# A change to a kernel

A Trainium2 kernel in raw Bass. Each change is traced through the code before it is run; then its result is given, and at the end why.

## The inputs

From the reference program:

~~~python
kernel_name = 'mk_seq_preln_d4_jaxref_r8_d32b67'
~~~

The reference program's inputs, by name, type and shape:

~~~text
L0_attn_hidden_states: float32 [2, 1024, 128]
L0_attn_w_attn: float32 [128, 384]
L0_attn_b_attn: float32 [384]
L0_attn_w_proj: float32 [128, 128]
L0_attn_b_proj: float32 [128]
L0_ffn_w_gate: int32 [384, 128]
L0_ffn_w_up: int32 [384, 128]
L0_ffn_w_down: int32 [128, 384]
L1_attn_Wq: float32 [128, 128]
L1_attn_bq: float32 [128]
L1_attn_Wk: float32 [128, 128]
L1_attn_bk: float32 [128]
L1_attn_Wv: float32 [128, 128]
L1_attn_bv: float32 [128]
L1_ffn_base_W: float32 [128, 128]
L1_ffn_base_b: float32 [128]
L1_ffn_shared_A: float32 [16, 128]
L1_ffn_shared_B: float32 [128, 16]
L1_ffn_routed_A: float32 [6, 16, 128]
L1_ffn_routed_B: float32 [6, 128, 16]
L1_ffn_router_W: float32 [6, 128]
L1_ffn_router_b: float32 [6]
L2_attn_Wq: float32 [128, 128]
L2_attn_bq: float32 [128]
L2_attn_Wk: float32 [128, 128]
L2_attn_bk: float32 [128]
L2_attn_Wv: float32 [128, 128]
L2_attn_bv: float32 [128]
L2_attn_Wo: float32 [128, 128]
L2_attn_bo: float32 [128]
L2_ffn_gate_w: float32 [128, 8]
L2_ffn_w1: float32 [8, 128, 256]
L2_ffn_b1: float32 [8, 256]
L2_ffn_w2: float32 [8, 256, 128]
L2_ffn_b2: float32 [8, 128]
L2_ffn_ln_g: float32 [8, 128]
L2_ffn_ln_b: float32 [8, 128]
L3_attn_W_qkv: float32 [128, 3072]
L3_attn_RF: float32 [16, 64, 64]
L3_attn_W_out: float32 [1024, 128]
L3_attn_b_out: float32 [128]
L3_ffn_gate_w: float32 [8, 128]
L3_ffn_w1: float32 [8, 512, 128]
L3_ffn_w2: float32 [8, 128, 512]
L3_ffn_w3: float32 [8, 512, 128]
~~~

## The kernel

This version passes the check below. Parts that the changes do not touch are left out, as marked.

~~~python
import collections
import itertools
from contextlib import ExitStack
import numpy as np
import concourse.bass as bass
from concourse import mybir
F32 = mybir.dt.float32
BF16 = mybir.dt.bfloat16
F32R = mybir.dt.float32r
I32 = mybir.dt.int32
ALU = mybir.AluOpType
ACT = mybir.ActivationFunctionType
AX = mybir.AxisListType
P = 128
B, S, D = 2, 1024, 128
T = B * S
NT = T // P
CH = 512
NC = T // CH
TPC = CH // P
LN_EPS = 1e-5
class Part:
    def __init__(self, ready, tensor=None, vector=None, scalar=None, gpsimd=None, sync=None,
                 before_norm=None, bias=None, early=True):
        self.ready, self.before_norm, self.bias, self.early = ready, before_norm or {}, bias, early
        self.tensor, self.vector, self.scalar, self.gpsimd, self.sync = tensor, vector, scalar, gpsimd, sync
class Norm:
    def __init__(self, nc, m, k, before, biased, counted):
        self.nc, self.m, self.k, self.before, self.biased, self.counted = nc, m, k, before, biased, counted
# ... lines 30 to 37 left out
    def split_xnT(self):
        self.split = tuple(self.m.rounded.take(name, [P, T], F32R) for name in ("x_high", "x_low"))
        self.m.splits += 1
        return self.split
# ... lines 42 to 78 left out
    def gpsimd(self, pool, bias):
# ... lines 80 to 82 left out
        for c in range(NC):
            ts = slice(c * TPC, (c + 1) * TPC)
# ... lines 85 to 88 left out
        for c in range(NC):
            if self.split:
                cs = slice(c * CH, (c + 1) * CH)
                high, low = self.split
                pool.wait_ge(m.x_high_set, self.split_value(c))
                nc.gpsimd.tensor_tensor(low[:, cs], m.xnT[:, cs], high[:, cs].bitcast(F32), ALU.subtract).then_inc(m.x_low_set, 1)
# ... lines 95 to 122 left out
    def copy_xnT(self, act, c):
        nc, m = self.nc, self.m
        while self.copied < min(c + 1, NC):
            n = self.copied
            act.wait_ge(m.ln_turned, self.value(n))
            nc.scalar.activation(m.xnT[:, n * CH:(n + 1) * CH], m.ps[:, self.banks[n % len(self.banks)], :], ACT.Copy).then_inc(m.ln_xnT, 1)
            if self.split:
                act.wait_ge(m.ln_xnT, self.value(n))
                nc.scalar.activation(self.split[0][:, n * CH:(n + 1) * CH], m.xnT[:, n * CH:(n + 1) * CH], ACT.Copy).then_inc(m.x_high_set, 1)
            self.copied += 1
def l0_attn(nc, m, A, sem, sb, norm):
    H, HD, PAD, GH = 16, 8, 32, 4
# ... lines 135 to 137 left out
    QC = S // CH
# ... lines 139 to 143 left out
    SCALE = HD ** -0.5
    BUFS, RING, LAG = 3, 6, 3
    sb("rounded", [P, 2 * S + P])
    m.rounded.fresh()
    log_high, log_low = (m.rounded.take(f"l0a_log_{n}", [P, S], F32R) for n in ("high", "low"))
    identr = m.rounded.take("l0a_identr", [P, P], F32R)
# ... lines 150 to 155 left out
    before = sb("l0a_before", [P, 2, P], BF16)
    parts = sb("l0a_parts", [P, 3, 2, 2 * CH], BF16)
# ... lines 158 to 166 left out
    ring = sb("l0a_ring", [P, RING - 1, GH, CH])
    numT = sb("l0a_numT", [P, 2, CH])
# ... lines 169 to 174 left out
    w_in, w_all = norm.loads(7)
# ... lines 176 to 189 left out
    PIECES = [piece for r in range(QC) for piece in
              [("diagonal", r, pair, 0) for pair in range(2)] +
              [("behind", i, pair, j) for i in range(r * TPC, (r + 1) * TPC) for pair in range(2) for j in range((i + 1) * P, S, CH)]]
    NP = len(PIECES)
    def probs(g):
        i = g % RING
        return m.xnT[:, :].rearrange("p (h n) -> p h n", h=GH) if i == 0 else ring[:, i - 1, :, :]
    def width(n):
        qc, kt = GROUPS[n]
        return min(CH, P * (kt + 1) - CH * qc)
    def piece_width(n):
        kind, _, _, j = PIECES[n]
        return CH if kind == "diagonal" else min(CH, S - j)
# ... lines 203 to 288 left out
    def sync(sp):
# ... lines 290 to 300 left out
        for c in range(NC):
            for j in range(2):
                sp.wait_ge(low_set, 2 * c + j + 1)
                for part, slot, step, n in RUNS[j]:
                    dst = scratch[j, slot:slot + step * (n - 1) + 1:step, :, c * CH:(c + 1) * CH].rearrange("s f t -> f s t")
                    src = parts[:, part, j, c % 2 * CH:(c % 2 + 1) * CH].unsqueeze(1).broadcast_to([P, n, CH])
# ... lines 307 to 332 left out
    def weight_at(n):
        qc, kt = GROUPS[n]
        return CH * qc - P * kt + S - P
# ... lines 336 to 344 left out
    def gpsimd(pool):
        pool.wait_ge(w_in, w_all)
        nc.gpsimd.tensor_scalar(logw[:, :], weight[:, :], 1e-30, None, ALU.max).then_inc(log_steps, 1)
        pool.wait_ge(log_steps, 2)
        nc.gpsimd.tensor_scalar(logw[:, :], logw[:, :], 1 / SCALE, None, ALU.mult).then_inc(log_steps, 1)
# ... lines 350 to 359 left out
    def tensor(pe):
        pe.wait_ge(w_in, w_all)
        for c in range(NC):
            norm.wait_xnT(pe, c)
            for j in range(2):
# ... lines 365 to 367 left out
                nc.tensor.matmul(m.ps[:, n % 4, :], w[:, j, :], m.xnT[:, c * CH:(c + 1) * CH], start=True, stop=True).then_inc(p_mm, 1)
            if c:
                pe.wait_ge(v_set, c)
            for t in range(c * TPC, (c + 1) * TPC):
                mm = nc.tensor.matmul(m.ps[:, 4, t % TPC * P:(t % TPC + 1) * P], m.xnT[:, t * P:(t + 1) * P], w[:, 2, :], start=True, stop=True)
# ... lines 373 to 380 left out
        def scores_by_query(u, n):
# ... lines 382 to 388 left out
            if kind == "diagonal":
                for e in range(2):
                    nc.tensor.matmul(m.ps[:, bank + e, :], identb[:, :], before[:, 0, :].unsqueeze(1).broadcast_to([P, TPC, P]),
                                     start=True, stop=False, skip_group_check=True)
                for i in range(TPC):
                    b = slice((at * TPC + i) * P, (at * TPC + i + 1) * P)
                    for e in range(2):
                        rows = slice(HALF * e, HALF * e + STACKED)
                        mm = nc.tensor.matmul(m.ps[:, bank + e, i * P:(i + 1) * P], qs[rows, u % BUFS, pair, b], ks[rows, u % BUFS, pair, b],
                                              start=False, stop=True, skip_group_check=True)
            else:
                wd = piece_width(n)
                for e in range(2):
                    rows = slice(HALF * e, HALF * e + STACKED)
# ... lines 403 to 411 left out
        def scores_by_key(u, at):
# ... lines 413 to 421 left out
            for e in range(2):
                rows = slice(HALF * e, HALF * e + LONG)
                bank = free_bank((h, e))
                mm = nc.tensor.matmul(m.ps[:, bank, 0:wd], ks[rows, u % BUFS, p, kt * P:(kt + 1) * P],
                                      qs[rows, u % BUFS, p, CH * qc:CH * qc + wd], start=True, stop=not (with_mask or with_log), skip_group_check=True)
                if not (with_mask or with_log):
                    mm.then_inc(s_mm, 1)
            if with_log:
                pe.wait_ge(log_steps, 7)
                for e in range(2):
                    nc.tensor.matmul(m.ps[:, BANK[h, e], 0:wd], identr, log_high[:, off:off + wd], start=False, stop=False, skip_group_check=True)
                    nc.tensor.matmul(m.ps[:, BANK[h, e], 0:wd], identr, log_low[:, off:off + wd], start=False, stop=True,
                                     skip_group_check=True).then_inc(s_mm, 1)
            if with_mask:
                for e in range(2):
                    nc.tensor.matmul(m.ps[:, BANK[h, e], wd - P:wd], identb[:, :], before[:, 1, :], start=False, stop=True,
                                     skip_group_check=True).then_inc(s_mm, 1)
        def times_v(u, n):
# ... lines 440 to 451 left out
            for h in range(GH):
                mm = nc.tensor.matmul(m.ps[PAD * h:PAD * h + HD + 1, 7, 0:wd], vones[:, b * TB + kt, u % G * GH + h, :],
                                      probs(u * NG + n)[:, h, 0:wd], start=(kt == TB - 1), stop=(n == LAST[qc]), skip_group_check=True)
# ... lines 455 to 477 left out
    def scalar(act):
        def high(n):
            cs = slice(n // 2 % 2 * CH, (n // 2 % 2 + 1) * CH)
# ... lines 481 to 484 left out
            nc.scalar.activation(parts[:, 0, n % 2, cs], m.ps[:, n % 4, :], ACT.Identity, bias=bqk[:, n % 2:n % 2 + 1]).then_inc(high_set, 1)
        def mid(n):
            cs = slice(n // 2 % 2 * CH, (n // 2 % 2 + 1) * CH)
            act.wait_ge(rest_set, n + 1)
            nc.scalar.activation(parts[:, 1, n % 2, cs], rest[:, n % 2, :], ACT.Copy).then_inc(mid_set, 1)
# ... lines 490 to 498 left out
        nc.scalar.activation(identr, m.ident[:, :], ACT.Copy)
        act.wait_ge(log_steps, 5)
        nc.scalar.activation(log_high, logw[:, :], ACT.Copy).then_inc(log_steps, 1)
        def exp(u, at):
# ... lines 503 to 508 left out
            for e in range(2):
                act.wait_ge(s_mm, 2 * h + e + 1)
                nc.scalar.activation(probs(g)[:, 2 * p + e, 0:wd], m.ps[:, BANK[h, e], 0:wd], ACT.Exp, scale=SCALE).then_inc(exps, 1)
        def take_numerators(u, qc):
# ... lines 513 to 516 left out
            nc.scalar.activation(numT[:, k % 2, :], m.ps[:, 7, :], ACT.Copy).then_inc(num_out, 1)
        def take_maxima(u, _):
            act.wait_ge(n_turned, u + 1)
            bank = m.ps[:, BANK["turn_max", u, 0], :].bitcast(BF16)
            nc.scalar.activation(mrows[:, u % 2, :], bank[0:GH * 3, :], ACT.Copy).then_inc(mrows_set, 1)
# ... lines 522 to 525 left out
        for c in range(NC):
# ... lines 527 to 529 left out
            nc.scalar.activation(oT, m.ps[:, c, :], ACT.Copy).then_inc(oT_set, 1)
    def vector(dve, after):
        def left_of_high(n):
            c = n // 2
            cs = slice(c % 2 * CH, (c % 2 + 1) * CH)
# ... lines 535 to 537 left out
            nc.vector.scalar_tensor_tensor(out=rest[:, n % 2, :], in0=m.ps[:, n % 4, :], scalar=bqk[:, n % 2:n % 2 + 1],
                                           in1=parts[:, 0, n % 2, cs], op0=ALU.add, op1=ALU.subtract).then_inc(rest_set, 1)
        left_of_high(0)
        for n in range(2 * NC):
            c = n // 2
            cs = slice(c % 2 * CH, (c % 2 + 1) * CH)
# ... lines 544 to 551 left out
            nc.vector.tensor_tensor(parts[:, 2, n % 2, cs], rest[:, n % 2, :], parts[:, 1, n % 2, cs], ALU.subtract).then_inc(low_set, 1)
# ... lines 553 to 556 left out
        def maximum(u, n):
# ... lines 558 to 560 left out
            heads = slice(2 * pair, 2 * pair + 2)
# ... lines 562 to 564 left out
            else:
                out, scores = negmax[:, u % 2, 1 + (j - (at + 1) * P) // CH, heads, at], m.ps[:, bank:bank + 2, 0:piece_width(n)]
# ... lines 567 to 594 left out
                                    turned[:, :, :, 0:HD], r.unsqueeze(3).broadcast_to([P, TPC, GH, HD]), ALU.mult).then_inc(o_set, 1)
        do = {"max": maximum, "split": split_maxima, "divide": divide}
        for what, u, n in schedule():
            if what in do:
                do[what](u, n)
        for c in range(NC):
            dve.wait_ge(y_mm, c + 1)
            dve.wait_ge(m.biased, norm.biased_value(c))
            xs = m.x[:, c * TPC:(c + 1) * TPC, :]
            nc.vector.tensor_tensor(xs, m.ps[:, c, :].rearrange("p (j d) -> p j d", d=D), xs, ALU.add).then_inc(x_done, 1)
            after(dve, c)
    m.spent += [(p_mm, 2 * NC), (high_set, 2 * NC), (rest_set, 2 * NC), (mid_set, 2 * NC), (low_set, 2 * NC), (v_mm, NC), (v_set, NC),
                (a_mm, NP * UNITS), (max_set, NP * UNITS), (nparts_set, UNITS), (n_turned, UNITS), (mrows_set, UNITS),
                (s_mm, 2 * HALVES * UNITS), (weighed, POOL_COUNT[-1]), (pv_mm, NG * UNITS), (num_out, QC * UNITS),
                (num_turned, QC * UNITS), (rec_set, QC * UNITS), (o_set, QC * UNITS), (o_turned, NC), (oT_set, NC), (y_mm, NC), (v_ones, 1),
                (cleared, 1), (nsplit, 5 * UNITS), (tails_in, 16 * 2 * BUFS), (log_steps, 7)]
    m.spent += [(stack_in[n], STACK * len(range(n, UNITS, BUFS))) for n in range(BUFS)]
    m.spent += [(mrows_in[n], 16 * GH * len(range(n, UNITS, BUFS))) for n in range(BUFS)]
    return Part([(x_done, norm.done(c)) for c in range(NC)], tensor=tensor, vector=vector, scalar=scalar, gpsimd=gpsimd, sync=sync,
                before_norm={"gpsimd": set_ones}, bias="L0_attn_b_proj")
def l0_ffn(nc, m, A, sem, sb, norm):
# ... lines 616 to 645 stand in the diff
            for f in range(FT):
# ... lines 647 to 655 stand in the diff
                down(c - 1)
        down(NC - 1)
    def scalar(act):
# ... lines 659 to 665 stand in the diff
            xs = m.x[:, c * TPC:(c + 1) * TPC, :]
            nc.vector.tensor_tensor(xs, m.ps[:, 4 + c % 2, :].rearrange("p (j d) -> p j d", d=D), xs, ALU.add).then_inc(x_done, 1)
            after(dve, c)
        for c in range(NC):
            for f in range(FT):
                s = c * FT + f
                dve.wait_ge(up_done, 2 * s + 2)
                dve.wait_ge(sg_done, s + 1)
                nc.vector.tensor_tensor(hT[:, c % 2, f, :], m.ps[:, 2 * (s % 2) + 1, :], sg[:, s % 2, :], ALU.mult).then_inc(h_done, 1)
            if c:
# ... lines 676 to 686 stand in the diff
    bcol = sb("l1a_bcol", [P, 2])
    bwide = sb("l1a_bwide", [P, 2, P])
    bias = sb("l1a_bias", [P, 5, D])
    kv0 = sb("l1a_kv0", [P, HB, 2, D])
    qkv1 = sb("l1a_qkv1", [P, HB, 3, D])
    prod = sb("l1a_prod", [P, 2, TPC * D])
    sc = sb("l1a_sc", [P, 2, TPC * H])
    mx, tot = sb("l1a_mx", [P, TPC * H]), sb("l1a_tot", [P, TPC * H])
    ex = sb("l1a_ex", [P, 2, TPC * H])
    w_in, w_all = norm.loads(8)
    widened, rot_mm, rot_set = sem("l1a_widened"), sem("l1a_rot_mm"), sem("l1a_rot_set")
    mm_done = sem("l1a_mm_done")
    taken = sem("l1a_taken")
    step, exps, x_done = sem("l1a_step"), sem("l1a_exps"), sem("l1a_x_done")
    ORDER = [t for half in range(2) for pos in range(2) for t in range(pos * HB + half * TPC, pos * HB + half * TPC + TPC)]
    def sync(sp):
        sp.dma_start(wqk[:, :, :], A["L1_attn_wqk"]).then_inc(w_in, 16)
        sp.dma_start(rope[:, :], A["L1_attn_rope"]).then_inc(w_in, 16)
        sp.dma_start(w[:, 0:2, :], A["L1_attn_wkvT"]).then_inc(w_in, 16)
        sp.dma_start(w[:, 4, :], A["L1_attn_wkvT"][:, 1, :]).then_inc(w_in, 16)
# ... lines 707 to 710 left out
    def widen(dve):
        dve.wait_ge(w_in, w_all)
        for j in range(2):
            ins = nc.vector.tensor_copy(bwide[:, j, :], bcol[:, j:j + 1].broadcast_to([P, P]))
        ins.then_inc(widened, 1)
    def rotate(pe):
        pe.wait_ge(w_in, w_all)
# ... lines 718 to 722 left out
    def take_rotated(act):
        act.wait_ge(rot_mm, 1)
        nc.scalar.activation(w[:, 2:4, :].rearrange("p a b -> p (a b)"), m.ps[:, 0, 0:2 * P], ACT.Copy)
        nc.scalar.activation(bias[:, 2:4, :].rearrange("p a b -> p (a b)"), m.ps[:, 0, 2 * P:4 * P], ACT.Copy).then_inc(rot_set, 1)
    def tensor(pe):
        pe.wait_ge(rot_set, 1)
        for n, t in enumerate(ORDER):
# ... lines 730 to 734 left out
            nc.tensor.matmul(m.ps[:, n % 4, 0:width], m.xnT[:, t * P:(t + 1) * P], cols, start=True, stop=True).then_inc(mm_done, 1)
    def scalar(act):
        norm.copy_xnT(act, NC - 1)
        for half in range(2):
            act.wait_ge(step, STEPS * half + 4)
            nc.scalar.activation(ex[:, :, :], sc[:, :, :], ACT.Exp, scale=SCALE).then_inc(exps, 1)
    STEPS = 11
    def vector(dve, after):
# ... lines 743 to 752 left out
        for half in range(2):
            dve.wait_ge(taken, 8 * half + 8)
            hs = slice(half * TPC, (half + 1) * TPC)
# ... lines 756 to 766 left out
            x1 = m.x[:, HB + half * TPC:HB + (half + 1) * TPC, :]
            nc.vector.scalar_tensor_tensor(out=x0, in0=v0, scalar=0.5, in1=x0, op0=ALU.mult, op1=ALU.add).then_inc(x_done, 1)
            after(dve, half)
            dve.wait_ge(exps, half + 1)
# ... lines 771 to 780 left out
            assert count[0] == STEPS * (half + 1)
        after(dve, 2)
        after(dve, 3)
    return Part([(x_done, 1), (x_done, 2), (step, STEPS), (step, 2 * STEPS)], tensor=tensor, vector=vector, scalar=scalar, sync=sync,
                before_norm={"vector": widen, "tensor": rotate, "scalar": take_rotated})
def l1_ffn(nc, m, A, sem, sb, norm):
    E, R = 6, 16
# ... lines 788 to 798 left out
    hT = sb("l1f_hT", [HID, 2, CH])
    w_in, w_all = norm.loads(4)
# ... lines 801 to 808 left out
    def tensor(pe):
        pe.wait_ge(w_in, w_all)
        for c in range(NC):
            norm.wait_xnT(pe, c)
            for j in range(TPC):
                t = c * TPC + j
                mm = nc.tensor.matmul(m.ps[:, c, j * W:(j + 1) * W], m.xnT[:, t * P:(t + 1) * P], wa[:, :], start=True, stop=True)
            mm.then_inc(h_mm, 1)
        norm.wait_xnT(pe, NC - 1)
        for c in range(NC + 1):
# ... lines 819 to 825 left out
            if c:
# ... lines 827 to 830 left out
                for j in range(TPC):
                    t = b * TPC + j
                    y = m.ps[:, 6 + b % 2, j * P:(j + 1) * P]
                    nc.tensor.matmul(y, m.xnT[:, t * P:(t + 1) * P], base[:, :], start=(j == 0), stop=False, skip_group_check=True)
                    mm = nc.tensor.matmul(y, hT[:, b % 2, j * P:(j + 1) * P], wb[:, :], start=False, stop=True, skip_group_check=True)
                mm.then_inc(y_mm, 1)
    def scalar(act):
# ... lines 838 to 840 left out
        for c in range(NC):
# ... lines 842 to 844 left out
            nc.scalar.activation(hT[:, c % 2, :], m.ps[0:HID, 4 + c % 2, :], ACT.Copy).then_inc(hT_set, 1)
    STEP_D = 3 + RANK_STEPS
    def vector(dve, after):
# ... lines 848 to 854 left out
        dve.wait_ge(w_in, w_all)
        hview = lambda c: m.ps[:, c, 0:TPC * W].rearrange("p (j w) -> p j w", w=W)
        for c in range(NC):
            dve.wait_ge(h_mm, c + 1)
            ts = slice(c * TPC, (c + 1) * TPC)
# ... lines 860 to 877 left out
        for c in range(NC):
            ts = slice(c * TPC, (c + 1) * TPC)
# ... lines 880 to 892 left out
def l2_attn(nc, m, A, sem, sb, norm):
    H, HD = 16, 8
# ... lines 895 to 906 left out
    low, expd = (early[:, n * 2 * CH:(n + 1) * 2 * CH].rearrange("p (a b) -> p a b", a=2) for n in range(2))
    pos = sb("l2a_pos", [P, 2, CH])
    phi = sb("l2a_phi", [P, 2, T])
# ... lines 910 to 917 left out
    oT = sb("l2a_oT", [P, CH])
    norm.bias_late = True
    w_in, w_all = norm.loads(6)
# ... lines 921 to 934 left out
    def clear(pool):
        pool.wait_ge(w_in, w_all)
# ... lines 937 to 951 left out
    def tensor(pe):
        pe.wait_ge(w_in, w_all)
        for c in range(NC):
            norm.wait_xnT(pe, c)
            cs = slice(c * CH, (c + 1) * CH)
            for j in range(2):
# ... lines 958 to 960 left out
                nc.tensor.matmul(m.ps[:, n % 4, :], w[:, j, :], m.xnT[:, cs], start=True, stop=True).then_inc(p_mm, 1)
            if c:
                pe.wait_ge(v_set, c)
            for t in range(c * TPC, (c + 1) * TPC):
                mm = nc.tensor.matmul(m.ps[:, 4, t % TPC * P:(t % TPC + 1) * P], m.xnT[:, t * P:(t + 1) * P], w[:, 2, :], start=True, stop=True)
# ... lines 966 to 976 left out
        def scores(t):
            pe.wait_ge(qm_set, t + 1)
            for g in range(G):
                if t:
                    pe.wait_ge(a_set, G * (t - 1) + g + 1)
                rows = slice(PAD * g, PAD * (g + 1))
                nc.tensor.matmul(m.ps[:, g, :], phi[rows, 1, t * P:(t + 1) * P], qm[rows, t % 2, :, :], start=True, stop=True).then_inc(a_mm, 1)
        def add_state(t):
            if t:
                pe.wait_ge(s_set, t)
            nc.tensor.matmul(m.ps[:, 7, 0:H * VW], ktok[:, t, :], vpad[:, t, :, 0:VW], start=(t % TB == 0), stop=True,
                             skip_group_check=True).then_inc(s_mm, 1)
        def numerators(t):
            if t:
                pe.wait_ge(n_out, t)
            if t % TB:
                pe.wait_ge(s_set, t)
                for g in range(G):
                    nc.tensor.matmul(m.ps[:, 4, g * P:(g + 1) * P], state[:, t % 2, 4 * g:4 * g + 4, :], phi[:, 0, t * P:(t + 1) * P],
                                     start=(g == 0), stop=False, skip_group_check=True)
            for g in range(G):
                pe.wait_ge(a_set, G * t + g + 1)
                for j in range(4):
                    mm = nc.tensor.matmul(m.ps[PAD * j:PAD * (j + 1), 4, g * P:(g + 1) * P], vpad[:, t, 4 * g + j, :],
                                          at[:, t % 2, g, j * P:(j + 1) * P], start=(t % TB == 0 and g == 0), stop=(g == G - 1),
                                          skip_group_check=True)
# ... lines 1003 to 1033 left out
    def scalar(act):
# ... lines 1035 to 1041 left out
        for c in range(NC):
            act.wait_ge(k_turned, c + 1)
            nc.scalar.activation(ktok[:, c * TPC:(c + 1) * TPC, :].rearrange("p t d -> p (t d)"), m.ps[:, 5, :], ACT.Copy).then_inc(ktok_set, 1)
        def oT_copy(c):
            act.wait_ge(o_turned, c + 1)
            nc.scalar.activation(oT[:, :], m.ps[:, 6, :], ACT.Copy).then_inc(oT_set, 1)
        for t in range(NT):
# ... lines 1049 to 1051 left out
            nc.scalar.activation(numT[:, t % 2, :], m.ps[:, 4, :], ACT.Copy).then_inc(n_out, 1)
# ... lines 1053 to 1055 left out
    def vector(dve, after):
# ... lines 1057 to 1061 left out
        dve.wait_ge(w_in, w_all)
        nc.vector.tensor_reduce(own[:, :], hmask[:, :].rearrange("p (g j) -> p j g", j=4), AX.X, ALU.add).then_inc(own_set, 1)
        lower(0)
        for n in range(2 * NC):
            if n + 1 < 2 * NC:
                lower(n + 1)
            if n % 2:
# ... lines 1069 to 1071 left out
                ts = slice(c * TPC, (c + 1) * TPC)
# ... lines 1073 to 1076 left out
            ph = phi[:, n % 2, c * CH:(c + 1) * CH]
# ... lines 1078 to 1117 left out
    return Part([(x_done, norm.done(c)) for c in range(NC)], tensor=tensor, vector=vector, scalar=scalar, gpsimd=gpsimd, sync=sync,
                before_norm={"gpsimd": clear}, bias="L2_attn_bo", early=False)
def l2_ffn(nc, m, A, sem, sb, norm):
    E, F = 8, 256
    FT = F // P
    W1, W2, B1 = 0, F, 2 * F
    EPS = 1e-6
    STEPS = E * NC
    m.rounded.fresh()
    x_high, x_low = norm.split_xnT()
    w = sb("l2f_w", [P, 2, 2 * F])
    w1_high, w1_low = (m.rounded.take(f"l2f_w1_{n}", [P, 2, F], F32R) for n in ("high", "low"))
    w2c = sb("l2f_w2c", [P, 2, FT, D])
    w2_mean = sb("l2f_w2_mean", [P, 2, FT])
    b1 = sb("l2f_b1", [P, E, FT])
# ... lines 1133 to 1136 left out
    b2_rows = m.rounded.take("l2f_b2_rows", [P, D], F32R)
    b2_mean, is_high, is_low = (sb(f"l2f_{n}", [2 * E, 1]) for n in ("b2_mean", "is_high", "is_low"))
    pick = m.rounded.take("l2f_pick", [P, E, P], F32R)
    hT = sb("l2f_hT", [P, 2, FT, CH])
# ... lines 1141 to 1146 left out
    wteT = sb("l2f_wteT", [E, T])
    gap, z12 = sb("l2f_gap", [P, NT]), sb("l2f_z12", [P, NT])
    small_in, small_all = norm.loads(6)
    w_in = [sem(f"l2f_w_in{u}") for u in range(2)]
# ... lines 1151 to 1153 left out
    up_done, h_done, o_done, z_done, squared = (sem(f"l2f_{n}") for n in ("up_done", "h_done", "o_done", "z_done", "squared"))
    scales, y_set, y_done = (sem(f"l2f_{n}") for n in ("scales", "y_set", "y_done"))
    def sync(sp):
# ... lines 1157 to 1162 left out
        sp.dma_start(b1[:, :, :], A["L2_ffn_w"][:, :, B1:B1 + FT].rearrange("e p n -> p e n")).then_inc(small_in, 16)
        for e in range(E):
# ... lines 1165 to 1167 left out
            sp.dma_start(w[:, e % 2, :], A["L2_ffn_w"][e, :, 0:2 * F]).then_inc(w_in[e % 2], 16)
    def tensor(pe):
        pe.wait_ge(small_in, small_all)
        for t in range(NT):
            if t % TPC == 0:
                norm.wait_xnT(pe, t // TPC)
            mm = nc.tensor.matmul(m.ps[:, 5, t * E:(t + 1) * E], m.xnT[:, t * P:(t + 1) * P], gate[:, :], start=True, stop=True)
        mm.then_inc(logits, 1)
        def up(n):
            e, c = divmod(n, NC)
            cs = slice(c * CH, (c + 1) * CH)
            if c == 0:
                pe.wait_ge(w1_low_set, e + 1)
            if n >= 2:
                pe.wait_ge(h_done, FT * (n - 1))
            for f in range(FT):
                fs = slice(f * P, (f + 1) * P)
                out = m.ps[:, 2 * (n % 2) + f, :]
                nc.tensor.matmul(out, w1_high[:, e % 2, fs], x_high[:, cs], start=True, stop=False)
                nc.tensor.matmul(out, w1_high[:, e % 2, fs], x_low[:, cs], start=False, stop=False)
                nc.tensor.matmul(out, w1_low[:, e % 2, fs], x_high[:, cs], start=False, stop=True).then_inc(up_done, 1)
        def down(n):
# ... lines 1190 to 1197 left out
            nc.tensor.matmul(m.ps[:, 4 + n % 2, :], pick[:, e, :], b2_rows[:, :].unsqueeze(1).broadcast_to([P, TPC, D]), start=True, stop=False,
                             skip_group_check=True)
            for f in range(FT):
                pe.wait_ge(h_done, FT * n + f + 1)
                for j in range(TPC):
                    mm = nc.tensor.matmul(m.ps[:, 4 + n % 2, j * P:(j + 1) * P], hT[:, n % 2, f, j * P:(j + 1) * P], w2c[:, e % 2, f, :],
                                          start=False, stop=(f == FT - 1), skip_group_check=True)
# ... lines 1205 to 1231 left out
    def scalar(act):
        def round_weights(e):
            act.wait_ge(w_in[e % 2], 16 * (e // 2 + 1))
            if e >= 2:
                act.wait_ge(up_done, FT * NC * (e - 1))
            nc.scalar.activation(w1_high[:, e % 2, :], w[:, e % 2, W1:W1 + F], ACT.Copy).then_inc(w1_high_set, 1)
        round_weights(0)
        norm.copy_xnT(act, NC - 1)
        act.wait_ge(small_in, small_all)
        def squares(n):
            act.wait_ge(z_done, n + 1)
            if n:
                act.wait_ge(squared, n)
            if n >= 4:
                act.wait_ge(scales, 3 * (n - 3))
            for j in range(TPC):
                ins = nc.scalar.activation(square[:, j, :], z[:, n % 3, j, :], ACT.Square, accum_out=ss[:, n % 4, j:j + 1])
            ins.then_inc(squared, 1)
        def turn(c):
            act.wait_ge(turned, c + 1)
            nc.scalar.activation(wteT[:, c * CH:(c + 1) * CH], m.ps[0:E, 6 + c % 2, :], ACT.Copy).then_inc(wteT_set, 1)
        for n in range(STEPS):
            e, c = divmod(n, NC)
            for f in range(FT):
                act.wait_ge(up_done, FT * n + f + 1)
                if n >= 2:
                    act.wait_ge(o_done, n - 1)
                nc.scalar.activation(hT[:, n % 2, f, :], m.ps[:, 2 * (n % 2) + f, :], ACT.Gelu, bias=b1[:, e, f:f + 1]).then_inc(h_done, 1)
            if n == 1:
                act.wait_ge(step, 2 + RANK_STEPS)
                nc.scalar.activation(gap[:, :], gap[:, :], ACT.Exp).then_inc(exps, 1)
# ... lines 1263 to 1272 stand in the diff
            pool.wait_ge(w1_high_set, e + 1)
            if e >= 2:
                pool.wait_ge(up_done, FT * NC * (e - 1))
            nc.gpsimd.tensor_tensor(w1_low[:, e % 2, :], w[:, e % 2, W1:W1 + F], w1_high[:, e % 2, :].bitcast(F32), ALU.subtract).then_inc(w1_low_set, 1)
            pool.wait_ge(w2_summed, 2 * e + 2)
            if e >= 2:
                pool.wait_ge(o_done, NC * (e - 1))
            for f in range(FT):
                ins = nc.gpsimd.tensor_scalar(w2c[:, e % 2, f, :], w[:, e % 2, W2 + f * D:W2 + (f + 1) * D], w2_mean[:, e % 2, f:f + 1], None, ALU.subtract)
            ins.then_inc(w2_centred, 1)
# ... lines 1283 to 1288 stand in the diff
            nc.gpsimd.tensor_scalar(ve[:, n % 4, :], ss[:, n % 4, :], 1.0 / D, EPS, ALU.mult, ALU.add).then_inc(scales, 1)
            pool.wait_ge(scales, 3 * n + 1)
            nc.gpsimd.tensor_tensor(rs[:, n % 4, :], ve[:, n % 4, :], m.power[:, 0:TPC], ALU.pow).then_inc(scales, 1)
            pool.wait_ge(scales, 3 * n + 2)
# ... lines 1293 to 1300 stand in the diff
            ins.then_inc(step, 1)
            count[0] += 1
            dve.wait_ge(step, count[0])
        def sum_weights(e):
            dve.wait_ge(w_in[e % 2], 16 * (e // 2 + 1))
            if e >= 2:
                dve.wait_ge(w2_centred, e - 1)
            nc.vector.tensor_reduce(w2_mean[:, e % 2, :], w[:, e % 2, W2:W2 + F].rearrange("p (f d) -> p f d", d=D), AX.X, ALU.add).then_inc(w2_summed, 1)
            dve.wait_ge(w2_summed, 2 * e + 1)
            nc.vector.tensor_scalar(w2_mean[:, e % 2, :], w2_mean[:, e % 2, :], 1.0 / D, None, ALU.mult).then_inc(w2_summed, 1)
        def bias_rows():
            dve.wait_ge(small_in, small_all)
            I = m.ident
            nc.vector.tensor_reduce(b2_mean[:, :], b2[:, :], AX.X, ALU.add).then_inc(b2_set, 1)
            nc.vector.tensor_reduce(is_high[:, :], I[0:2 * E, 0:E], AX.X, ALU.add).then_inc(b2_set, 1)
            nc.vector.tensor_reduce(is_low[:, :], I[0:2 * E, E:2 * E], AX.X, ALU.add).then_inc(b2_set, 1)
            nc.vector.memset(b2_rows[:, :].bitcast(F32), 0.0).then_inc(b2_set, 1)
            nc.vector.tensor_tensor(pick[:, :, :], I[:, 0:E].unsqueeze(2).broadcast_to([P, E, P]), I[:, E:2 * E].unsqueeze(2).broadcast_to([P, E, P]),
                                    ALU.add).then_inc(b2_set, 1)
            dve.wait_ge(b2_set, 5)
            nc.vector.tensor_scalar(b2_mean[:, :], b2_mean[:, :], 1.0 / D, None, ALU.mult).then_inc(b2_set, 1)
# ... lines 1322 to 1361 left out
                ins = nc.vector.scalar_tensor_tensor(out=y[:, j, :], in0=z[:, n % 3, j, :], scalar=wrs[:, n % 4, j:j + 1], in1=lng[:, e, :],
                                                     op0=ALU.mult, op1=ALU.mult)
            ins.then_inc(y_set, 1)
            dve.wait_ge(y_set, n + 1)
            xs = m.x[:, c * TPC:(c + 1) * TPC, :]
            nc.vector.tensor_tensor(xs, y[:, :, :], xs, ALU.add).then_inc(y_done, 1)
        def add_biases(c):
            dve.wait_ge(lnb_mm, c + 1)
            xs = m.x[:, c * TPC:(c + 1) * TPC, :]
            nc.vector.tensor_tensor(xs, m.ps[:, 6 + c % 2, :].rearrange("p (j d) -> p j d", d=D), xs, ALU.add).then_inc(lnb_added, 1)
        for n in range(STEPS):
            e, c = divmod(n, NC)
            sums(n)
            if n == 1:
                weights()
            if n >= 2:
                add(n - 2)
                if n - 2 >= STEPS - NC:
                    after(dve, n - 2 - (STEPS - NC))
            if n == 5:
                dve.wait_ge(y_done, n - 1)
# ... lines 1383 to 1389 stand in the diff
            after(dve, n - (STEPS - NC))
    return Part([(y_done, STEPS - NC + c + 1) for c in range(NC)], tensor=tensor, vector=vector, scalar=scalar, gpsimd=gpsimd, sync=sync,
                early=False)
def l3_attn(nc, m, A, sem, sb, norm):
    HEADS, DH, R = 16, 64, 64
    RT = HEADS * R // P
    TB = S // P
    SW = D + 1
    sb("rounded", [P, ROUNDED])
    m.rounded.fresh()
    x_high, x_low = norm.split_xnT()
    wrf_high, wrf_low = (m.rounded.take(n, [P, 2 * RT, P], F32R) for n in ("wrf_high", "wrf_low"))
    wqk = sb("l3a_wqk", [P, 2 * RT, D])
    rf = sb("l3a_rf", [P, RT, P])
    wv = sb("l3a_wv", [P, RT, P])
    wout = sb("l3a_wout", [P, RT, D])
    rows = sb("l3a_rows", [P, 2])
    sel = m.rounded.take("l3a_sel", [P, RT, P], F32R)
    rn = m.rounded.take("l3a_rn", [P, 2, CH], F32R)
    kmask = sb("l3a_kmask", [P, RT, 32])
    blocks = sb("l3a_blocks", [P, P])
# ... lines 1411 to 1416 left out
    phiq = sb("l3a_phiq", [P, 2, RT, CH])
    sel_in = phiq[:, 0, 0:2, :].rearrange("p a (b c) -> p (a b) c", c=P)
    recip, high, rest = (phik[:, n // 2, n % 2 * CH:(n % 2 + 1) * CH] for n in range(3))
    norm.banks = (7,)
    w_in, w_all = norm.loads(8)
# ... lines 1422 to 1447 left out
    def before_norm(pe):
        pe.wait_ge(w_in, w_all)
# ... lines 1450 to 1454 left out
    def tensor(pe):
# ... lines 1456 to 1459 left out
        def phi_k(n):
# ... lines 1461 to 1465 left out
            for h in range(2):
                mm = product(m.ps[:, 2 * (n % 2) + h, :], (x_high[:, n * P:(n + 1) * P], x_low[:, n * P:(n + 1) * P]),
                             (wrf_high[:, RT + 4 * h:RT + 4 * h + 4, :], wrf_low[:, RT + 4 * h:RT + 4 * h + 4, :]))
            mm.then_inc(k_mm, 1)
        def phi_k_xn(n):
# ... lines 1471 to 1474 left out
            for r in range(RT):
                mm = nc.tensor.matmul(m.ps[:, 4 + r // 3, r % 3 * SW:(r % 3 + 1) * SW], phik[:, n % 2, r * P:(r + 1) * P],
                                      m.xn1[:, n, :], start=(t == 0 and r % 3 == 0), stop=(t == TB - 1), skip_group_check=True)
# ... lines 1478 to 1501 left out
        def phi_q(c, rs):
            for r in rs:
# ... lines 1504 to 1506 left out
                product(m.ps[:, n % 2, :], (wrf_high[:, r, :], wrf_low[:, r, :]),
                        (x_high[:, c * CH:(c + 1) * CH], x_low[:, c * CH:(c + 1) * CH])).then_inc(q_mm, 1)
        def normaliser(c):
# ... lines 1510 to 1514 left out
            for r in range(RT):
                g = 32 * (r % 4)
                mm = nc.tensor.matmul(m.ps[g:g + 32, 2, :], knorm[:, b, r, :], phiq[:, c % 2, r, :], start=(r < 4), stop=(r >= 4),
                                      skip_group_check=True)
# ... lines 1519 to 1524 left out
        def outputs(c, r):
            b = c // (NC // B)
            pe.wait_ge(scaled, c * RT + r + 1)
            for j in range(TPC):
                mm = nc.tensor.matmul(m.ps[:, 5, j * P:(j + 1) * P], phiq[:, c % 2, r, j * P:(j + 1) * P], mix[:, b, r, :],
                                      start=(r == 0 and j == 0), stop=(r == RT - 1), skip_group_check=True)
# ... lines 1531 to 1560 left out
    def scalar(act):
        for n in range(4):
            act.wait_ge(prod, n + 1)
            nc.scalar.activation(wrf_high[:, 4 * n:4 * n + 4, :].rearrange("p a b -> p (a b)"), m.ps[:, n, :], ACT.Copy).then_inc(prod_high, 1)
    def low_products(dve):
        dve.wait_ge(w_in, w_all)
# ... lines 1567 to 1571 left out
    def scalar_main(act):
        def s_copy(b):
            act.wait_ge(s_mm, b + 1)
            for q in range(3):
                k = min(3, RT - 3 * q)
                cp = nc.scalar.activation(s_sb[:, b, 3 * q:3 * q + k, :].rearrange("p a b -> p (a b)"), m.ps[:, 4 + q, 0:k * SW], ACT.Copy)
# ... lines 1578 to 1591 left out
        def tail_copy(b, dst, n):
            act.wait_ge(tail_mm, n)
            nc.scalar.activation(dst.rearrange("p (a b) c -> p a (b c)", a=2), m.ps[:, 6:8, :], ACT.Copy).then_inc(tail_act, 1)
# ... lines 1595 to 1606 left out
    def vector(dve, after):
# ... lines 1608 to 1633 left out
        def scale(c, r):
# ... lines 1635 to 1645 left out
        for c in range(NC + 1):
            if c < NC and c % (NC // B) == 0:
                mask_kv(c // (NC // B))
            for r in range(RT):
                if c:
                    scale(c - 1, r)
# ... lines 1652 to 1655 left out
    return Part([(x_done, norm.done(c)) for c in range(NC)], tensor=tensor, vector=vector, scalar=scalar_main, sync=sync,
                before_norm={"tensor": before_norm, "scalar": scalar, "vector": low_products}, bias="L3_attn_b_out")
def l3_ffn(nc, m, w_dram, gate_dram, sem, sb, sb_late, norm):
    E, F = 8, 512
    FT = F // P
    W1, W3, W2 = 0, F, 2 * F
# ... lines 1662 to 1665 left out
    WBUFS = 3
    w_up = sb("l3f_w_up", [P, WBUFS, 2 * F])
    w_down = sb("l3f_w_down", [P, E, F])
# ... lines 1669 to 1698 left out
    sg = sb_late("l3f_sg", [P, 2, F])
    hT = sb_late("l3f_hT", [P, 2, F])
# ... lines 1701 to 1703 left out
    w_in = sem("l3f_w_in")
# ... lines 1705 to 1711 left out
    turned, xgT_set, up_done, sg_done, h_done, down_done, y_set = (m.again() for _ in range(7))
    back_in = [m.again() for _ in range(NC)]
    y_done = sem("l3f_y_done")
    def sync(sp):
        sp.dma_start(gate[:, :], gate_dram).then_inc(gate_in, 16)
        for e in range(E):
            sp.dma_start(w_down[:, e, :], w_dram[e, :, W2:W2 + F]).then_inc(w_in, 16)
# ... lines 1719 to 1723 left out
        for s in range(TILES):
            which = sp.value_load(expert_i[0:1, s:s + 1], min_val=0, max_val=E - 1)
            if s >= WBUFS:
                sp.wait_ge(*up_done(2 * (s - WBUFS + 1)))
            sp.dma_start(w_up[:, s % WBUFS, :], w_dram[bass.ds(which, 1), :, 0:2 * F].rearrange("e p n -> p (e n)")).then_inc(w_up_in[s % WBUFS].sem, 16)
# ... lines 1729 to 1731 left out
        for c in range(NC):
            for half in range(2):
                ts = slice(half * NT + c * TPC, half * NT + (c + 1) * TPC)
# ... lines 1735 to 1765 left out
    def tensor(pe):
        pe.wait_ge(gate_in, gate_all)
        for t in range(NT):
            if t % TPC == 0:
                norm.wait_xnT(pe, t // TPC)
            last = nc.tensor.matmul(m.ps[:, 5, t * E:(t + 1) * E], m.xnT[:, t * P:(t + 1) * P], gate[:, :], start=True, stop=True)
# ... lines 1772 to 1776 left out
        nc.tensor.matmul(ranks, earlier[:, :], chosen[:, :, :].rearrange("p t e -> p (t e)"), start=True, stop=False, skip_group_check=True)
        for t in range(NX - 1):
            mm = nc.tensor.matmul(ranks[:, (t + 1) * E:NX * E], ones[:, :], chosen[:, t, :].unsqueeze(1).broadcast_to([P, NX - 1 - t, E]),
                                  start=False, stop=(t == NX - 2), skip_group_check=True)
# ... lines 1781 to 1786 left out
        def turn(s):
            pe.wait_ge(gathered[s % RING], 16 * (s // RING + 1))
            if s >= 2:
                pe.wait_ge(*xgT_set(s - 1))
            nc.tensor.transpose(m.ps[:, 6 + s % 2, 0:P], xg[:, s % RING, :], m.ident[:, :]).then_inc(turned.sem, 1)
        def up(s):
# ... lines 1793 to 1796 left out
            for half, at in enumerate((W1, W3)):
                for f in range(FT):
                    mm = nc.tensor.matmul(m.ps[:, 2 * (s % 2) + half, f * P:(f + 1) * P], w_up[:, s % WBUFS, at + f * P:at + (f + 1) * P],
                                          xgT[:, s % 2, :], start=True, stop=True)
                mm.then_inc(up_done.sem, 1)
        def down(s):
# ... lines 1803 to 1809 left out
            for f in range(FT):
                mm = nc.tensor.matmul(m.ps[:, 4 + s % 2, 0:D], hT[:, s % 2, f * P:(f + 1) * P], w_down[:, bass.ds(which, 1), f * P:(f + 1) * P].rearrange("p e n -> p (e n)"),
                                      start=(f == 0), stop=(f == FT - 1))
            mm.then_inc(down_done.sem, 1)
        turn(0)
        turn(1)
        up(0)
        for s in range(TILES):
            if s + 2 < TILES:
                turn(s + 2)
# ... lines 1820 to 1822 left out
    def scalar(act):
        norm.copy_xnT(act, NC - 1)
        def silu(s):
            act.wait_ge(*up_done(2 * s + 1))
            if s >= 2:
                act.wait_ge(*h_done(s - 1))
            nc.scalar.activation(sg[:, s % 2, :], m.ps[:, 2 * (s % 2), :], ACT.Silu).then_inc(sg_done.sem, 1)
        silu(0)
        for s in range(TILES):
            if s + 1 < TILES:
                silu(s + 1)
            if s == 1:
                act.wait_ge(*shifted(1))
                nc.scalar.activation(e1[:, :, :], d1[:, :, :], ACT.Exp, scale=-1.0).then_inc(exps.sem, 1)
                act.wait_ge(*shifted(2))
                nc.scalar.activation(e2[:, :, :], d2[:, :, :], ACT.Exp, scale=-1.0).then_inc(exps.sem, 1)
# ... lines 1839 to 1841 left out
            nc.scalar.activation(y[:, s % RING, :], m.ps[:, 4 + s % 2, 0:D], ACT.Copy).then_inc(y_set.sem, 1)
    TB = NX // 4
    def vector(dve, after):
# ... lines 1845 to 1873 left out
        def places():
# ... lines 1875 to 1905 left out
            for q in range(4):
                ts = slice(q * TB, (q + 1) * TB)
                nc.vector.tensor_tensor(at_place[:, ts, :], place[:, ts].unsqueeze(2).broadcast_to([P, TB, P]),
                                        count[:, :].unsqueeze(1).broadcast_to([P, TB, P]), ALU.is_equal).then_inc(found.sem, 1)
        def lists():
# ... lines 1911 to 1920 left out
            then(nc.vector.tensor_scalar(wrap[:, :], token[:, :], float(T), -float(T), ALU.is_ge, ALU.mult))
# ... lines 1922 to 1931 left out
        def copy_turned(s):
            dve.wait_ge(*turned(s + 1))
            if s >= 2:
                dve.wait_ge(*up_done(2 * s - 2))
            nc.vector.tensor_copy(xgT[:, s % 2, :], m.ps[:, 6 + s % 2, 0:P]).then_inc(xgT_set.sem, 1)
        def hidden(s):
            dve.wait_ge(*up_done(2 * s + 2))
            dve.wait_ge(*sg_done(s + 1))
            if s >= 2:
                dve.wait_ge(*down_done(s - 1))
            nc.vector.tensor_tensor(hT[:, s % 2, :], m.ps[:, 2 * (s % 2) + 1, :], sg[:, s % 2, :], ALU.mult).then_inc(h_done.sem, 1)
# ... lines 1943 to 1955 left out
        for c in range(NC):
            dve.wait_ge(*back_in[c](32))
            for half, z in enumerate((z1, z2)):
                if half:
                    dve.wait_ge(*half_added(c + 1))
                for t in range(c * TPC, (c + 1) * TPC):
                    ins = nc.vector.scalar_tensor_tensor(out=m.x[:, t, :], in0=back[:, half * NT + t, :], scalar=z[:, t:t + 1], in1=m.x[:, t, :],
                                                         op0=ALU.mult, op1=ALU.add)
                ins.then_inc(y_done if half else half_added.sem, 1)
# ... lines 1965 to 1997 left out
        self.sem, self.spent = sem, spent
    def __call__(self, n):
        return self.sem, self.spent + n
class Arena:
    def __init__(self, area):
        self.area, self.used = area, 0
    def fresh(self):
        self.used = 0
        return self.take
    def take(self, name, shape, dt=F32):
        size = {F32: 4, F32R: 4, I32: 4, BF16: 2}[dt]
        words = (int(np.prod(shape[1:])) * size + 31) // 32 * 8
        assert self.used + words <= self.area.shape[1], (name, self.used, words)
        flat = self.area[0:shape[0], self.used:self.used + words]
        self.used += words
        flat = (flat if dt in (F32, F32R) else flat.bitcast(dt))[:, 0:int(np.prod(shape[1:]))]
        if len(shape) == 2:
            return flat
        names = "abcd"[:len(shape) - 1]
        return flat.rearrange(f"p ({' '.join(names)}) -> p {' '.join(names)}", **{n: k for n, k in zip(names[1:], shape[2:])})
def program(nc, A, out, parts):
    with ExitStack() as ctx:
        def sb(name, shape, dt=F32):
            return ctx.enter_context(nc.sbuf_tensor(name, shape, dt))
        def sem(name):
            return ctx.enter_context(nc.semaphore(name))
        m = Memory()
        m.ps = ctx.enter_context(nc.psum_tensor("ps", [P, 8, 512], F32))
# ... lines 2026 to 2030 left out
        m.xnT = sb("xnT", [P, T])
# ... lines 2032 to 2047 left out
        m.token_rows = nc.dram_tensor("token_rows", (T, D), F32, kind="Internal").ap()
# ... lines 2049 to 2053 left out
        m.rounded = Arena(sb("rounded", [P, ROUNDED], F32R))
        start = Part([(m.x_in[c], 16) for c in range(NC)])
        built = []
        for k, name in enumerate(parts):
            sb = arenas[k % 2].fresh()
# ... lines 2059 to 2074 left out
            if name == "l3_ffn":
                late = arenas[0].fresh()
                late("rounded", [P, ROUNDED])
# ... lines 2078 to 2106 left out
        def _(pe):
            for norm, part in built:
                if "tensor" in part.before_norm:
                    part.before_norm["tensor"](pe)
# ... lines 2111 to 2113 left out
        def _(dve):
            for norm, part in built:
                if "vector" in part.before_norm:
                    part.before_norm["vector"](dve)
# ... lines 2118 to 2120 left out
        def _(act):
            for norm, part in built:
                if "scalar" in part.before_norm:
                    part.before_norm["scalar"](act)
                part.scalar(act)
        @block.gpsimd
        def _(pool):
            nc.gpsimd.memset(m.xn1[:, :, D:D + 1], 1.0).then_inc(m.set_up, 1)
            nc.gpsimd.memset(m.power[:, :], -0.5).then_inc(m.set_up, 1)
            for norm, part in built:
                if "gpsimd" in part.before_norm:
                    part.before_norm["gpsimd"](pool)
# ... lines 2133 to 2136 left out
def layouts(a):
    c = np.ascontiguousarray
    f = {}
    f["x"] = c(a["L0_attn_hidden_states"]).reshape(T, D)
# ... lines 2141 to 2145 left out
    f["L3_ffn_gate_w"] = c(np.asarray(a["L3_ffn_gate_w"]).T)
# ... lines 2147 to 2151 left out
    f["L0_attn_bqk"] = c(mix(np.asarray(a["L0_attn_b_attn"])[:256].reshape(2, D)).T)
# ... lines 2153 to 2157 left out
    before = np.where(np.tril(np.ones((P, P)), -1) > 0, -1e30, 0)
    f["L0_attn_before"] = c(np.stack([before, before.T], axis=1)).astype(bf16)
# ... lines 2160 to 2162 left out
    f["L0_ffn_w"] = c(np.stack([np.asarray(a["L0_ffn_w_gate"]).T, np.asarray(a["L0_ffn_w_up"]).T,
                                np.asarray(a["L0_ffn_w_down"]).T.reshape(3, P, D).transpose(1, 0, 2).reshape(P, 384)], axis=1))
    f["L1_attn_wqk"] = c(np.stack([a["L1_attn_Wq"], a["L1_attn_Wk"]], axis=1))
    f["L1_attn_wkvT"] = c(np.stack([np.asarray(a["L1_attn_Wk"]).T, np.asarray(a["L1_attn_Wv"]).T], axis=1))
# ... lines 2167 to 2170 left out
    turn = np.zeros((8, 8), np.float32)
    for j in range(8):
        turn[j, j] += np.cos(theta[j])
        turn[(j + 4) % 8, j] += np.sin(theta[j]) * (-1 if j < 4 else 1)
    f["L1_attn_rope"] = np.kron(np.eye(16, dtype=np.float32), turn)
    ra, rbm = np.asarray(a["L1_ffn_routed_A"]), np.asarray(a["L1_ffn_routed_B"])
    f["L1_ffn_wa"] = c(np.concatenate([ra.reshape(96, D), a["L1_ffn_shared_A"], a["L1_ffn_router_W"]], axis=0).T)
    f["L1_ffn_wb"] = c(np.concatenate([rbm.transpose(0, 2, 1).reshape(96, D), np.asarray(a["L1_ffn_shared_B"]).T], axis=0))
    f["L1_ffn_base"] = c(np.asarray(a["L1_ffn_base_W"]).T)
# ... lines 2180 to 2182 left out
    f["L2_attn_w"] = c(np.stack([np.asarray(a[f"L2_attn_W{n}"]).T for n in "qkv"], axis=1))
    f["L2_attn_wo"] = c(np.asarray(a["L2_attn_Wo"]).T)
# ... lines 2185 to 2193 left out
    f["L3_attn_wqkT"] = c(w[:, :2048].T.reshape(16, P, D).transpose(1, 0, 2))
# ... lines 2195 to 2214 left out
def kernel(**inputs):
# ... lines 2216 to 2220 left out
    A["scratch"] = nc.dram_tensor("scratch", (2, 6, P, T), BF16, kind="Internal").ap()
    out = nc.dram_tensor("out", (T, D), F32, kind="ExternalOutput").ap()
# ... lines 2223 to 2225 left out
~~~

## The check

Each version is built for the chip and then run in the instruction-level simulator with its race detector on. The run must end, and the outputs must be finite and agree with the reference within bounds. A version can fail by a data race, a semaphore race, a deadlock, NaN or inf, wrong values, a read of memory that it has not written, or a refusal by the build. The simulator fills memory that was never written with NaN and refuses most reads of bytes that still belong to an earlier tile. The race detector takes semaphore waits and drains, with what follows from them, as order. Queue order serves between TensorE's matmuls and transposes, except in the row-tile case below; on another engine it does not order a compute instruction's write after an earlier compute instruction's read, whatever the distance. It also counts as data races, when nothing orders them, two engines on one PSUM bank and 32-partition quadrant, reads included; two matmuls from different row tiles of one tiling mode into one bank and quadrant; and two Pool instructions in which different Q7 cores both read or both write the same 16 partitions, the cores being counted from each operand's start partition. A wait on an engine's compute instruction covers its earlier compute instructions. Most reads of SBUF or PSUM bytes last written under another tensor's name are refused, padding included.

## Change 1, to the kernel above

~~~diff
--- before.py
+++ after.py
@@ -616,30 +616,36 @@
     F = 384
     FT = F // P
     SCALE = 1.0 / 127.0
+    m.rounded.fresh()
+    x_high, x_low = norm.split_xnT()
+    w_up = m.rounded.take("l0f_w_up", [P, 2, F], F32R)
     wi = sb("l0f_wi", [P, 3, F], I32)
-    w = sb("l0f_w", [P, 3, F])
+    w_down = sb("l0f_w_down", [P, F])
     sg = sb("l0f_sg", [P, 2, CH])
     hT = sb("l0f_hT", [P, 2, FT, CH])
     w_in, w_all = norm.loads(1)
-    w_scaled = sem("l0f_w_scaled")
+    w_set = sem("l0f_w_set")
     up_done = sem("l0f_up_done")
     sg_done, h_done = sem("l0f_sg_done"), sem("l0f_h_done")
     down_done, x_done = sem("l0f_down_done"), m.x_done
     def sync(sp):
         sp.dma_start(wi[:, :, :], A["L0_ffn_w"]).then_inc(w_in, 16)
-    def dequantise(dve):
-        dve.wait_ge(w_in, w_all)
-        nc.vector.tensor_scalar(w[:, :, :], wi[:, :, :], SCALE, None, ALU.mult).then_inc(w_scaled, 1)
+    def widen(act):
+        act.wait_ge(w_in, w_all)
+        nc.scalar.activation(w_up[:, :, :], wi[:, 0:2, :], ACT.Copy).then_inc(w_set, 1)
+        nc.scalar.activation(w_down[:, :], wi[:, 2, :], ACT.Copy, scale=SCALE * SCALE).then_inc(w_set, 1)
     def tensor(pe):
         def gates(c):
             norm.wait_xnT(pe, c)
+            cs = slice(c * CH, (c + 1) * CH)
             for f in range(FT):
                 s = c * FT + f
                 if s >= 2:
                     pe.wait_ge(h_done, s - 1)
                 for half in range(2):
-                    nc.tensor.matmul(m.ps[:, 2 * (s % 2) + half, :], w[:, half, f * P:(f + 1) * P], m.xnT[:, c * CH:(c + 1) * CH],
-                                     start=True, stop=True).then_inc(up_done, 1)
+                    out, lhsT = m.ps[:, 2 * (s % 2) + half, :], w_up[:, half, f * P:(f + 1) * P]
+                    nc.tensor.matmul(out, lhsT, x_high[:, cs], start=True, stop=False)
+                    nc.tensor.matmul(out, lhsT, x_low[:, cs], start=False, stop=True).then_inc(up_done, 1)
         def down(c):
             if c >= 2:
                 pe.wait_ge(x_done, norm.done(c - 2))
@@ -647,9 +653,9 @@
                 pe.wait_ge(h_done, c * FT + f + 1)
                 for j in range(TPC):
                     mm = nc.tensor.matmul(m.ps[:, 4 + c % 2, j * P:(j + 1) * P], hT[:, c % 2, f, j * P:(j + 1) * P],
-                                          w[:, 2, f * P:(f + 1) * P], start=(f == 0 and j == 0), stop=(f == FT - 1), skip_group_check=True)
+                                          w_down[:, f * P:(f + 1) * P], start=(f == 0 and j == 0), stop=(f == FT - 1), skip_group_check=True)
             mm.then_inc(down_done, 1)
-        pe.wait_ge(w_scaled, 1)
+        pe.wait_ge(w_set, 2)
         for c in range(NC):
             gates(c)
             if c:
@@ -659,7 +665,7 @@
         for s in range(NC * FT):
             norm.copy_xnT(act, s // FT + 1)
             act.wait_ge(up_done, 2 * s + 1)
-            nc.scalar.activation(sg[:, s % 2, :], m.ps[:, 2 * (s % 2), :], ACT.Silu).then_inc(sg_done, 1)
+            nc.scalar.activation(sg[:, s % 2, :], m.ps[:, 2 * (s % 2), :], ACT.Silu, scale=SCALE).then_inc(sg_done, 1)
     def vector(dve, after):
         def add(c):
             dve.wait_ge(down_done, c + 1)
@@ -676,11 +682,12 @@
                 add(c - 1)
         add(NC - 1)
     return Part([(x_done, norm.done(c)) for c in range(NC)], tensor=tensor, vector=vector, scalar=scalar, sync=sync,
-                before_norm={"vector": dequantise})
+                before_norm={"scalar": widen})
 def l1_attn(nc, m, A, sem, sb, norm):
     H, HD = 16, 8
     HB = NT // 2
     SCALE = HD ** -0.5
+    sb("rounded", [P, 2 * T + 2 * 384])
     wqk = sb("l1a_wqk", [P, 2, D])
     rope = sb("l1a_rope", [P, P])
     w = sb("l1a_w", [P, 5, D])
@@ -1263,10 +1270,10 @@
             if n == 4:
                 for c in range(NC):
                     turn(c)
+            if c == 0 and e + 1 < E:
+                round_weights(e + 1)
             if n:
                 squares(n - 1)
-            if c == 1 and e + 1 < E:
-                round_weights(e + 1)
         squares(STEPS - 1)
     def gpsimd(pool):
         def split_weights(e):
@@ -1283,6 +1290,8 @@
         split_weights(0)
         for n in range(STEPS):
             e, c = divmod(n, NC)
+            if c == 0 and e + 1 < E:
+                split_weights(e + 1)
             if n >= 4:
                 pool.wait_ge(y_set, n - 3)
             pool.wait_ge(squared, n + 1)
@@ -1293,8 +1302,6 @@
             if n == 0:
                 pool.wait_ge(wte_set, 1)
             nc.gpsimd.tensor_tensor(wrs[:, n % 4, :], rs[:, n % 4, :], wte[:, c * TPC:(c + 1) * TPC, e], ALU.mult).then_inc(scales, 1)
-            if c == 1 and e + 1 < E:
-                split_weights(e + 1)
     def vector(dve, after):
         count = [0]
         def then(ins):
@@ -1383,7 +1390,7 @@
                 for k in range(NC):
                     add_biases(k)
                 dve.wait_ge(lnb_added, NC)
-            if c == 1 and e + 1 < E:
+            if c == 0 and e + 1 < E:
                 sum_weights(e + 1)
         for n in (STEPS - 2, STEPS - 1):
             add(n)
~~~

### Trace

1. Hunks, in order.
   - l0_ffn buffers: `x_high`, `x_low` and `w_up` come from `m.rounded`. `w_down` replaces `w`, and `w_set` replaces `w_scaled`.
   - l0_ffn preparation: `dequantise` on VectorE becomes `widen` on ScalarE.
   - l0_ffn gates: two F32R matmuls per output into bank `2*(s%2)+half`.
   - l0_ffn down and Silu: `w_down`, `w_set >= 2`, and `scale=SCALE`.
   - `before_norm` now goes to the scalar queue.
   - l1_attn: a `rounded` reservation of 2*T + 2*384 words.
   - l2_ffn: `round_weights`, `split_weights` and `sum_weights` for e+1 move from c == 1 to c == 0.

2. Does the scaling still give the same function? Before, gate, up and down each carried 1/127. Now the raw gate is scaled inside Silu, up stays raw, and down carries SCALE*SCALE. The product silu(g/127) * u_raw * wd/127^2 equals the old one. The Trainium skill states ACTIVATE as func(scale * in + bias), so the Copy with scale is meaningful. The bias is zero in all of them.

3. Is precision kept? `w_up` holds the integer codes converted to F32R. With scale 1/127 they look like 8-bit codes, which are short significands and exact. xnT is split into a rounded high part and a remainder, and both are multiplied. No low part is needed for an exact weight.

4. Accumulation flags. For s=0, half=0, bank 0: `start=True, stop=False`, then `start=False, stop=True` on the same 512 columns. Half 1 uses bank 1. s=1 uses banks 2 and 3. s=2 waits for h_done 1 before bank 0. s=11 waits for h_done 10. `up_done` still rises once per half, on the second matmul, so 2*s+1 and 2*s+2 keep their meaning: 1 and 2 first, 23 and 24 last.

5. Who writes x_high and x_low? `copy_xnT` writes xnT, waits on ln_xnT, and writes high with x_high_set. The Pool loop waits for `split_value(c)` and writes low with x_low_set. Setting `self.split` enables both. `m.splits` becomes 1 here, so l2_ffn is 2 and l3_attn 3. The body of `split_value` and of `wait_xnT` is left out, but the passing kernel already has two splitting norms and so needs a base per split.

6. Could the Pool detour deadlock at c=0? Pool first goes through all four chunks of the norm, then the subtractions. The norm input is l0_attn's result, which waits on nothing in l0_ffn. ScalarE at s=0 calls `copy_xnT(act, 1)` and copies chunks 0 and 1 before `up_done >= 1`. PE needs low(0), which needs high(0). No cycle appears.

7. Size of the rounded area. x_high is 2048 words, x_low 2048, w_up 768, total 4864. The l1_attn reservation is 2*2048+768 = 4864 words, exact. l2_ffn already takes at least 2048+2048+512+512+128+1024 = 6272 words, so `take` does not assert. l1_attn's own buffers add 256+128+640+8+256+640+2048+3072+1024+128+64+64+128 = 8456 words, giving 13320. l0_attn in the same arena already holds a 10240-word ring plus 3072 words of parts plus 2176 and 1024, which is 16512, so the arena is large enough.

8. Does the rounded area collide with live bytes of l0_attn? The reservations in parts 0 and 6, and the late one over `arenas[0]`, suggest that `rounded` lies at the start of arena 0. x_high is written after ln_turned of the l0_ffn norm. That PE transpose follows all l0_attn matmuls in the PE queue, and a wait on it covers them. The log tables at words 0 to 2175 are therefore finished, and words 2176 to 4095 likewise for low.

9. `widen` is earlier than that: it follows `part.scalar` of l0_attn in the ACT queue, with only `w_in` as a new wait. It writes words 4096 to 4863. ACT has by then waited for the last `o_turned`, so scores, masks and times_v are complete. Still possibly running are the last output projections, which read `oT` and the projection weight. `before`, `parts`, `ring` and `numT` come after a 2176-word reserve and lines 150 to 155. The declarations that place the projection weight and `oT` are left out. If the weight is the fourth slab of an early `w`, it would end near word 2688. No printed line puts a live reader in 4096 to 4863.

10. Does ACT's own earlier read matter, such as logw? That read raised log_steps, PE waited for 7, and ACT waited for PE afterwards. A wait chain orders it.

11. The next overwrites of that area: l1_attn buffers start at word 4864, so its early loads miss w_up, x_high and x_low. l1_attn's write of xnT comes after a PE transpose that follows l0_ffn gates, which waited for x_low. Pool's read of xnT is therefore ordered too.

12. l2_ffn, trip n=0. Pool runs split_weights(0), then split_weights(1), which needs w1_high_set 2 and w2_summed 4. ACT does both Gelu for n=0, then round_weights(1). VectorE does sums(0), which needs down(0), which needs w2_centred 1 from split_weights(0), then sum_weights(1). Pool's n=0 scales are first needed by add(0) at VectorE n=2. No cycle.

13. Trip n=4, e=1. Pool's split_weights(2) waits up_done 8, o_done 4 and w2_summed 6. VectorE reaches sum_weights(2) after sums(4) and add(2), whose scales Pool gave at n=2. It waits w2_centred 1. ACT's round_weights(2) waits up_done 8, already passed since its Gelu waited for 9 and 10. squares(3) comes after, and sums(4) should need only older squares.

14. Last prefetch, n=24, e=6: split_weights(7) waits up_done 48 and o_done 24, both from steps up to 23. Down(23) needs nothing from Pool's step 24. Slot w1_high[1] held expert 5, whose Pool reader is ordered through w1_low_set 6, PE, and up_done 48. w2_mean is guarded by w2_centred 6. The slot waits still cover every reader after the move.

15. Weighing: arithmetic, capacity, semaphore counts and the earlier prefetch close. The riskiest new access is ScalarE's `w_up` write over arena 0 while l0_attn's last projection runs. The last `o_turned` wait closes everything but `oT` and the projection weight, whose placement is left out. The forecast is a pass, with a data race as the remaining risk.

Verdict before the run: it passes the check (chance of passing: 77 in 100).

### Result

The version deadlocked.

~~~text
DeadlockException: Deadlock detected!
simulate(): machine quiescent with 5 timeline(s) still parked — deadlock:
  Core 0: PL waits for ACT, ACT waits for PE, PE waits for PL.
  Core 0: PL is stuck at I-13992 (EventSemaphore, just before kernel.py:1283): l2f_w1_high_set (Sem210) is 2 and must be >= 3. ACT I-12783 (Activation, kernel.py:1244) would add 1, but comes 5 instructions after I-12776, where ACT is stuck; 4 more instructions would add to it.
  Core 0: ACT is stuck at I-12776 (EventSemaphore, just before kernel.py:1266): l2f_up_done (Sem215) is 16 and must be >= 17. PE I-5154 (Matmult, kernel.py:1195) would add 1, but comes 3 instructions after I-5151, where PE is stuck; 47 more instructions would add to it.
  Core 0: PE is stuck at I-5151 (EventSemaphore, just before kernel.py:1193): l2f_w1_low_set (Sem211) is 2 and must be >= 3. PL I-13993 (TensorTensor, kernel.py:1283) would add 1, but comes 1 instruction after I-13992, where PL is stuck; 5 more instructions would add to it.
  Core 0: SP is stuck at I-246 (EventSemaphore, just before kernel.py:1175): l2f_w1_low_set (Sem211) is 2 and must be >= 3. PL I-13993 (TensorTensor, kernel.py:1283) would add 1, but comes 1 instruction after I-13992, where PL is stuck; 5 more instructions would add to it.
  Core 0: DVE is stuck at I-10388 (EventSemaphore, just before kernel.py:1369): l2f_scales (Sem220) is 12 and must be >= 15. PL I-14000 (TensorScalarPtr, kernel.py:1298) would add 1, but comes 6 instructions after I-13992, where PL is stuck; 83 more instructions would add to it.
~~~

## Trying a fix

PL waits in `split_weights(2)` for `l2f_w1_high_set` 3, and the count is 2. ACT already waits for `l2f_up_done` 17, the first Gelu of n=8, so `round_weights(2)` was skipped at n=4. There `for c in range(NC): turn(c)` leaves `c` at 3, and the moved `if c == 0 and e + 1 < E` then fails. The old test `c == 1` fired at n=5, where that loop does not run. PE's `up(8)` needs `l2f_w1_low_set` 3 from PL, which closes the cycle; SP and DVE wait behind PL. The repair can keep the step's chunk number through the turns. A separate loop name does so and keeps the earlier prefetch. VectorE's loop already uses `k`, and Pool's printed trip does not rebind `c`.

~~~diff
--- before.py
+++ after.py
@@ -1269,6 +1269,6 @@
                 nc.scalar.activation(gap[:, :], gap[:, :], ACT.Exp).then_inc(exps, 1)
             if n == 4:
-                for c in range(NC):
-                    turn(c)
+                for k in range(NC):
+                    turn(k)
             if c == 0 and e + 1 < E:
                 round_weights(e + 1)
~~~

ScalarE now reaches `round_weights(2)` at n=4, where `up_done` 8 is already met, so Pool can raise `w1_low_set` to 3 and `up(8)` can start. Later rounds fall at n=8 to 24 with the same slot waits. No buffer or count changes. The run already passed l0_ffn and the first l2_ffn steps; the remaining risk is a race or a wait in the later steps or in the l3 parts. Chance of passing: 92 in 100.

The patched version passed the check.

The pass confirms that restoring the emission of `round_weights(2)` clears the deadlock, and no second fault showed; the patched version was not run on a chip. The rename cures the fault and gives up nothing of the change. The forecast's "No buffer or count changes" is false for counts: the restored call adds one increment, so ScalarE's stream holds 8 increments of `w1_high_set` instead of 7. The printed lines show no other place to mend.

## Why change 1 failed

The deciding rule is Python's: a `for` loop in a function rebinds its name there and leaves the last value behind, and a false `if` emits no instruction. Before the change neither the 0 from `divmod` nor the leftover 3 equalled the tested 1. The wait cycle is in the instruction streams themselves, so a chip would hang too (not run); the Trainium skill, in "Debugging Trainium Hangs", lists unsatisfiable semaphore waits as a cause.

The trace in hindsight. Step 13 went wrong. It says "ACT's round_weights(2) waits up_done 8, already passed", which assumes the call exists. The step checked the waits inside the call but not the condition that emits it. The printed diff context shows `if n == 4:`, `for c in range(NC):` and `turn(c)` directly above the added `if c == 0 and e + 1 < E:`. Running that trip by hand, through the loop and then the test, gives false. The claim in step 15 that the semaphore counts and the earlier prefetch close falls with it.

Step 14's counts for n = 24 (48, 24 and 6) recount correctly, but they describe a trip that the failing run never reached. The patched version runs it and passes.

To carry over. When a conditional call in an unrolled Python loop is moved or its test value changed, evaluate the test on every special trip and look for an inner loop above it that rebinds a name in the test. Then count that each matching producer call is really emitted once per expert.
